# A change to a kernel

A Trainium2 kernel in Tile. Each change is traced through the code before it is run; then its result is given, and at the end why.

## The inputs

From the reference program:

~~~python
kernel_name = 'mk_gnn_ffn_d2_gnn_r16_6a7632'
~~~

The reference program's inputs, by name, type and shape:

~~~text
x: float32 [3125, 256]
src: int32 [50000]
dst: int32 [50000]
L0_gnn_W: float32 [256, 512]
L0_gnn_b: float32 [256]
L0_ffn_Wg: float32 [8, 256]
L0_ffn_bg: float32 [8]
L0_ffn_W1: float32 [8, 1024, 256]
L0_ffn_b1: float32 [8, 1024]
L0_ffn_W2: float32 [8, 256, 1024]
L0_ffn_b2: float32 [8, 256]
L1_gnn_W1: float32 [256, 256]
L1_gnn_W2: float32 [256, 256]
L1_gnn_b: float32 [256]
L1_ffn_router_w: float32 [8, 256]
L1_ffn_w1: float32 [8, 256, 256]
L1_ffn_b1: float32 [8, 256]
L1_ffn_w2: float32 [8, 256, 256]
L1_ffn_b2: float32 [8, 256]
~~~

## The kernel

This version passes the check below. Parts that the changes do not touch are left out, as marked.

~~~python
from contextlib import ExitStack
import concourse.bass as bass
import concourse.tile as tile
from concourse import mybir
from concourse.masks import make_identity
from concourse._compat import with_exitstack
F32 = mybir.dt.float32
F16 = mybir.dt.float16
BF16 = mybir.dt.bfloat16
I32 = mybir.dt.int32
AF = mybir.ActivationFunctionType
OP = mybir.AluOpType
AX = mybir.AxisListType
P = 128
D = 256
N = 3125
T = (N + P - 1) // P
LAST = N - (T - 1) * P
# ... lines 19 to 28 left out
KC = 416
NE = 8
H = 1024
HC = H // P
KD = D // P
EPS = 1e-5
# ... lines 35 to 41 stand in the diff
def tokens(h):
    t0, t1 = HALVES[h]
    return min(t1 * P, N) - t0 * P
def extra(h):
    each = tokens(h) - UNITS[h] * P
    return max(min(-(-each // (SX * P)) * m, (2 * tokens(h) - m * (UNITS[h] * P - SX * P + 1)) // (SX * P))
               for m in range(1, NE + 1))
assert max(extra(h) for h in range(2)) <= XS
W = 4
GT = P // W
GW = (T * GT + P - 1) // P
# ... lines 53 to 56 left out
def groups(n, size, first=0):
    return [(a, min(a + size, n)) for a in range(first, n, size)]
def run(steps):
    while True:
        try:
            next(steps)
        except StopIteration as end:
            return end.value
# ... lines 65 to 71 left out
def gnn_ffn_kernel(ctx: ExitStack, tc: tile.TileContext, x, src_a, src_d, dst_d, dst_row,
# ... lines 73 to 76 left out
    const = ctx.enter_context(tc.tile_pool(name="const", bufs=1))
    keep = ctx.enter_context(tc.tile_pool(name="keep", bufs=1))
    small = ctx.enter_context(tc.tile_pool(name="small", bufs=2))
    psum = ctx.enter_context(tc.tile_pool(name="psum", bufs=2, space=PSUM))
    dram = ctx.enter_context(tc.tile_pool(name="dram", bufs=1, space=bass.MemoryType.DRAM))
    def bank(shape, dtype, tag, bufs=2):
        return psum.tile(shape, dtype, tag=tag, name=tag, bufs=bufs)
    ENGINES = {mybir.EngineType.PE, mybir.EngineType.DVE, mybir.EngineType.Activation,
               mybir.EngineType.Pool, mybir.EngineType.SP}
    in_order = ExitStack()
    in_order.enter_context(tc.manual_schedule(engines=ENGINES))
    X = keep.tile([P, T, D], F32)
# ... lines 89 to 94 left out
    iota_i = const.tile([P, KC], I32)
    nc.gpsimd.iota(iota_i, pattern=[[1, KC]], base=0, channel_multiplier=0)
    ident = const.tile([P, P], F32)
    make_identity(nc, ident)
    lanei = const.tile([P, 1], I32)
    nc.gpsimd.iota(lanei, pattern=[[0, 1]], base=0, channel_multiplier=1 << 12)
    wexp = const.tile([P, GP], I32)
    nc.gpsimd.iota(wexp, pattern=[[8, GP]], base=3, channel_multiplier=0)
    nodei = const.tile([P, T], I32)
# ... lines 104 to 109 stand in the diff
                            pattern=[[1, NE], [-1, NE]], channel_multiplier=0)
    upper = const.tile([P, P], F32)
    nc.gpsimd.memset(upper, 1.0)
    nc.gpsimd.affine_select(out=upper, in_=upper, compare_op=OP.is_gt, fill=0.0, base=0,
                            pattern=[[1, P]], channel_multiplier=-1)
    eps = const.tile([P, 1], F32)
    nc.vector.memset(eps, EPS)
    zero_b = const.tile([P, 2 * D], BF16)
# ... lines 118 to 122 left out
    fi = keep.tile([P, nf], I32)
    nc.vector.memset(fi, 1 << 20)
    iota_f = const.tile([P, KC], F32)
    iota_h = const.tile([P, KC], F16)
    iota_b = const.tile([P, P], BF16)
    before = const.tile([P, NE, NE], BF16)
    upper_b = const.tile([P, P], BF16)
    tile1 = const.tile([P, T, 2], BF16)
    ones_f = const.tile([P, P], F32)
# ... lines 132 to 137 stand in the diff
        nc.vector.tensor_copy(iota_f, iota_i)
        nc.vector.tensor_copy(iota_h, iota_i)
        nc.vector.tensor_copy(iota_b, iota_i[:, :P])
        nc.vector.tensor_copy(before, before_f)
        nc.vector.tensor_copy(upper_b, upper)
        nc.vector.tensor_copy(tile1, iota_i[:, 1:T + 1, None].to_broadcast([P, T, 2]))
        nc.vector.memset(ones_f, 1.0)
# ... lines 145 to 150 stand in the diff
    fconst = of_first.enter_context(tc.tile_pool(name="fconst", bufs=1, side="right", reuse_waits="tile"))
    gWo = fconst.tile([P, KD, D + 2 * NE], F32)
    nc.scalar.dma_start(out=gWo[:, :, :D], in_=gW[:D, :].rearrange("(k p) o -> p k o", p=P))
# ... lines 154 to 159 left out
    fWgt = const.tile([P, KD, NE], F32)
# ... lines 161 to 174 left out
    rWt = const.tile([P, KD, NE], F32)
    nc.scalar.dma_start(out=rWt, in_=rW.rearrange("(k p) e -> p k e", p=P))
    wtab = dram.tile([NB, 2, P], I32, name="wtab")
    deg = keep.tile([P, T], F32)
    has = keep.tile([P, T], F32)
    nbr = keep.tile([P, T], I32)
    chunk = keep.tile([P, T], I32)
    def clear_steps(ytab):
        rows = ytab.shape[0]
        whole = rows // P
        cleared = ytab[:whole * P, :].rearrange("(p r) d -> p r d", p=P)
        for a, b in groups(whole, 8):
            nc.sync.dma_start(out=cleared[:, a:b, :], in_=zeros[:, None, :].to_broadcast([P, b - a, D]))
# ... lines 188 to 197 stand in the diff
    mvx = fconst.tile([P, T, 2], F32)
    dev = fconst.tile([P, T], F32)
    gates = fconst.tile([P, 2, NE], F32)
# ... lines 201 to 261 left out
    xp = of_norm.enter_context(tc.tile_pool(name="front", bufs=1, side="right", reuse_waits="tile"))
# ... lines 263 to 268 left out
    with tc.tile_pool(name="edges", bufs=2, reuse_waits="tile") as ep:
# ... lines 270 to 278 left out
        clears = [c for h in range(2) for c in (clear_steps(tabs1[h][1]),)]
# ... lines 280 to 377 left out
        last = ep.tile([P, T], F32, bufs=1)
# ... lines 379 to 381 left out
        group = ep.tile([P, T], I32, bufs=1)
# ... lines 383 to 400 left out
        assert not any(next(c, 1) is None for c in clears)
# ... lines 402 to 448 left out
        shape = [P, t1 - t0, NE]
        mine = pre[:, t0:t1]
        part = gp.tile([P, HALVES[0][1], NE], F32, name="part")[:, :t1 - t0]
# ... lines 452 to 460 left out
    def gate_of_norm(gp, t0, t1):
        shape = [P, t1 - t0, NE]
        mine = pre[:, t0:t1]
        part = gp.tile([P, HALVES[0][1], NE], F32, name="part")[:, :t1 - t0]
# ... lines 465 to 469 left out
    def store_rows(xtab, h, t0, t1, xn):
        first = HALVES[h][0]
        nc.sync.dma_start(out=xtab[(t0 - first) * P:(t1 - first) * P, :].rearrange("(t p) d -> p t d", p=P),
                          in_=xn[:, :t1 - t0, :])
    def rank_steps(rp, rank, score, a, b):
        shape = [P, rank.shape[1], NE, NE]
        beat = rp.tile(shape, BF16, name="top_beat")[:, a:b]
        tie = rp.tile(shape, BF16, name="top_tie")[:, a:b]
        mine = score[:, a:b, :, None].to_broadcast([P, b - a, NE, NE])
        other = score[:, a:b, None, :].to_broadcast([P, b - a, NE, NE])
        nc.vector.tensor_tensor(beat, other, mine, OP.is_gt)
        yield
        nc.vector.tensor_tensor(tie, other, mine, OP.is_equal)
        yield
        nc.vector.tensor_mul(tie, tie, before[:, None, :, :].to_broadcast([P, b - a, NE, NE]))
        nc.vector.tensor_add(beat, beat, tie)
        yield
# ... lines 487 to 494 stand in the diff
            self.lists = {}
        def column(self, c):
            for (a, b), lists in self.lists.items():
                if a <= c < b:
                    return [x[:, c - a:c - a + 1] for x in lists]
    class Scores:
        def __init__(self, rp, h, score=None):
            n = HALVES[h][1] - HALVES[h][0]
            self.rp, self.n = rp, n
            self.score = rp.tile([P, n, NE], F32, name="score") if score is None else score
            self.rank = rp.tile([P, n, NE], F32, name="top_rank")
            self.ex = rp.tile([P, n, NE], F32, name="ex")
        def exps(self):
            high = self.rp.tile([P, self.n], F32, name="high")
            nc.vector.tensor_reduce(high, self.score, AX.X, OP.max)
            nc.vector.tensor_tensor(self.ex, self.score, high[:, :, None].to_broadcast([P, self.n, NE]), OP.subtract)
            nc.scalar.activation(self.ex, self.ex, AF.Exp)
        def ranked(self, a, b):
            yield from rank_steps(self.rp, self.rank, self.score, a, b)
    def route(*args):
        r = Routed(adds=True)
        for _ in route_steps(r, *args):
            pass
        return r
    def route_steps(r, rp, h, pl, layer, sc=None):
        t0, t1 = HALVES[h]
        n = t1 - t0
        room = float(UNITS[h] * P)
        softmax_first = sc is None
        sc = sc or Scores(rp, h)
        best = rp.tile([P, n, NE], F32, name="best")
        sel = rp.tile([P, n, NE], F32, name="sel")
        if softmax_first:
            nc.vector.tensor_copy(sc.score, pl)
            sc.exps()
            total = rp.tile([P, n], F32, name="total")
            nc.vector.tensor_reduce(total, sc.ex, AX.X, OP.add)
            nc.vector.reciprocal(total, total)
# ... lines 533 to 540 stand in the diff
        selb = rp.tile([P, NE, n], BF16, name="selb")
        nc.vector.tensor_copy(selb, sel.rearrange("p t e -> p e t"))
        yield
        yield
        pp = bank([P, 2, NE, n], F32, "sa", 1)
# ... lines 546 to 572 left out
        r.last = keep.tile([P, NE], F32, tag=f"last{layer}{h}", name="last")
# ... lines 574 to 590 left out
        nc.vector.tensor_sub(one[1], sel, best)
        r.at = keep.tile([P, 2, n], F32, tag=f"at{layer}{h}", name="at")
        for i in range(2):
# ... lines 594 to 596 left out
            nc.vector.tensor_reduce(r.at[:, i, :], got, AX.X, OP.add)
        yield
        r.weight = keep.tile([P, 2, n], F32, tag=f"weight{layer}{h}", name="weight")
        if t1 == T:
# ... lines 601 to 607 stand in the diff
            yield
            yield
        comb = rp.tile([P, n, NE], F32, name="comb")
        nc.vector.scalar_tensor_tensor(comb, sc.rank, 1.5, sc.ex, OP.is_lt, OP.mult)
        total = rp.tile([P, n], F32, name="top_total")
        nc.vector.tensor_reduce(total, comb, AX.X, OP.add)
# ... lines 614 to 616 left out
        yield
        for i in range(2):
            got = rp.tile([P, n, NE], F32, name="got")
# ... lines 620 to 630 stand in the diff
        n = t1 - t0
        nl = c1 - c0
        ati = rp.tile([P, 2, n], I32, name="ati")
        nc.vector.tensor_copy(ati, r.at)
# ... lines 635 to 688 left out
        take = keep.tile([P, nl], I32, tag=f"take{layer}{h}{c0}", name="take")
        whole = rp.tile([P, nl], I32, name="whole")
# ... lines 691 to 706 left out
        r.done = True
    def extra_sets(rp, h, r, layer):
        past = rp.tile([1, XS, NE], F32, name="xpast")
        nc.vector.tensor_tensor(past, iota_f[0:1, :XS, None].to_broadcast([1, XS, NE]),
                                r.last[0:1, None, :].to_broadcast([1, XS, NE]), OP.is_ge)
        who = rp.tile([1, XS], F32, name="who")
        nc.vector.tensor_reduce(who, past, AX.X, OP.add)
        r.expert = keep.tile([1, XS], I32, tag=f"expert{layer}{h}", name="expert")
        nc.vector.tensor_scalar(r.expert, who, float(NE - 1), None, OP.min)
        for _ in list_steps(r, rp, h, layer, FIXED[h], FIXED[h] + XS * SX):
            pass
    def score_steps(sp, h, t0, t1, pl, Wt, xtab, also=None, kept=None, queue=nc.sync):
        first = HALVES[h][0]
        mv = norm_stats(lambda t: X[:, t, :], list(range(t0, t1)), "x")
        yield
        xn = kept if kept is not None else sp.tile([P, 5 if t1 - t0 > 1 else 1, D], F32, name="xn5" if t1 - t0 > 1 else "xn1")
        for t in range(t0, t1):
            normed(xn[:, t - t0, :], X[:, t, :], mv, t - t0)
            if also:
                also(t, xn[:, t - t0, :])
        yield
        yield
        for a, b in groups(t1 - t0, 2):
            pt = bank([P, 2, KD, P], F32, "tr")
            for i in range(a, b):
                for k in range(KD):
                    nc.tensor.transpose(pt[:, i - a, k, :], xn[:, i, k * P:(k + 1) * P], ident)
            hT = sp.tile([P, 2, KD, P], F32, name="hT2", bufs=2)
            nc.scalar.copy(hT[:, :b - a], pt[:, :b - a])
            yield
            yield
            for i in range(a, b):
                for k in range(KD):
                    nc.tensor.matmul(pl[:, t0 + i - first, :], hT[:, i - a, k, :], Wt[:, k, :],
                                     start=(k == 0), stop=(k == KD - 1))
        if kept is None:
            queue.dma_start(out=xtab[(t0 - first) * P:(t1 - first) * P, :].rearrange("(t p) d -> p t d", p=P),
                            in_=xn[:, :t1 - t0, :])
        return xn
    def alone(dma, table, fresh=False):
        group = f"{table.name}{fresh}"
        tc.declare_no_dep(dma.ins, group=group, reason="other rows of the table")
        tc.add_to_no_dep_group(group, dma.ins)
    def sums_of(h, e, x):
        return f"out {h} {e} {x}"
    def fixed(h):
        return [(h, e, None) for e in range(NE)]
    def extras_of(h):
        return [(h, None, x) for x in range(XS)]
    def load_weights(fp, weights, nh, e, got, part):
        W1, b1, W2, b2 = weights
        if part == 0:
            w1 = fp.tile([P, KD, nh * P], F32, name="w1")
            nc.sync.dma_start(out=w1, in_=W1[e].rearrange("e (k p) h -> p (e k) h", p=P))
            bt = fp.tile([P, 1, nh], F32, name="bt", bufs=3)
            nc.sync.dma_start(out=bt, in_=b1[:, e, :])
            got += [w1, bt]
        else:
            w2 = fp.tile([P, nh, D], F32, name="w2")
            nc.sync.dma_start(out=w2, in_=W2[e].rearrange("e (c p) d -> p (e c) d", p=P))
# ... lines 767 to 774 stand in the diff
        who, turned = {}, {}
        taken = {}
        at = [0, 0]
        loads, gathers = [], []
        def units(k):
            h, e, x = sets[k]
            return (UNITS[h] * e, UNITS[h]) if x is None else (FIXED[h] + SX * x, SX)
        def slot():
            for b in beside:
                next(b, None)
        def expert(k):
# ... lines 786 to 788 left out
            if (h, x) not in who:
                mine = [i for g, _, i in sets if g == h and i is not None]
                _, regs = nc.values_load_multi_w_load_instructions(
# ... lines 792 to 796 left out
        def load(k, part):
            if k < len(sets) and len(loaded.setdefault(k, [])) == 2 * part:
                load_weights(fp, weights, nh, expert(k), loaded[k], part)
        for k, (h, e, x) in enumerate(sets):
            c, n = units(k)
            if routed[h].by_place:
                loads.append((k, h, c, n))
            else:
                gathers += [(k, h, c + j) for j in range(n)]
        def take(most, ahead=3):
            while loads and loads[0][0] < len(turned) + ahead and routed[loads[0][1]].done:
                k, h, c, n = loads.pop(0)
# ... lines 809 to 817 stand in the diff
                taken.setdefault(k, []).append(g)
                at[0] += 1
                most -= 1
        def turn(k):
            if k < len(sets):
                n = units(k)[1]
                while len(taken.get(k, ())) < n:
                    take(1)
                if k or nh > 2:
                    turned[k] = fp.tile([P, KD, max(UNITS) * P], F32, name="xs", bufs=1)
                for i in range(KD):
                    px = bank([P, max(UNITS), P], F32, "tr")
# ... lines 830 to 832 left out
                if not routed[sets[k][0]].by_place:
                    at[1] += n
        with tc.manual_schedule(engines=ENGINES):
# ... lines 836 to 849 stand in the diff
                    now[0] = k
                c0, n = units(k)
                w1, bt, w2, b2t = loaded[k]
                hid = first if nh == 2 and k == 0 else fp.tile([P, nh, max(UNITS) * P], F32, name="hid",
                                                               bufs=2 if nh == 2 else 1)
                for c in range(nh):
                    ph = bank([P, max(UNITS) * P], F32, "big")
# ... lines 857 to 866 left out
                slot()
                for j in range(n):
                    py = bank([P, D], F32, "y")
                    for c in range(nh):
                        nc.tensor.matmul(py, hid[:, c, j * P:(j + 1) * P], w2[:, c, :],
                                         start=(c == 0), stop=(c == nh - 1))
                        if c % 2 and c < nh - 1:
                            slot()
                    y = fp.tile([P, D], F32, name="y", bufs=4 if nh > 2 else 10)
                    nc.vector.tensor_add(y, py, b2t)
# ... lines 877 to 892 stand in the diff
                    slot()
                load(k + lead, 1)
            for b in beside:
                for _ in b:
                    pass
    def results(fp, h, ytab, t0, t1, bufs=2):
        first = HALVES[h][0]
        y2 = fp.tile([P, 2, 2, D], F32, name="y2", bufs=bufs)
        whole = min(t1, T - 1)
        if whole > t0:
            nc.sync.dma_start(out=y2[:, :whole - t0],
                              in_=ytab[2 * (t0 - first) * P:2 * (whole - first) * P, :]
                              .rearrange("(t p i) d -> p t i d", p=P, i=2))
        if t1 == T:
            nc.sync.dma_start(out=y2[:LAST, T - 1 - t0],
                              in_=ytab[2 * (T - 1 - first) * P:, :].rearrange("(p i) d -> p i d", i=2))
        return y2
    def combine(h, weight, y2, t0, t):
        n = P if t < T - 1 else LAST
        i0 = t - HALVES[h][0]
        for i in range(2):
            nc.vector.scalar_tensor_tensor(X[:n, t, :], y2[:n, t - t0, i, :], weight[:n, i, i0:i0 + 1],
                                           X[:n, t, :], OP.mult, OP.add)
    def combine_all(fp, h, r, ytab, over):
        for t0, t1 in groups(HALVES[h][1], 2, HALVES[h][0]):
# ... lines 918 to 930 stand in the diff
    some_in = keep.tile([P, T], F32)
    qs = keep.tile([P, GW * P, 2], BF16)
    cs = keep.tile([P, GW * P, 2], BF16)
    def windows():
        with tc.tile_pool(name="windows", bufs=1, reuse_waits="tile") as wp:
# ... lines 936 to 938 left out
            nc.gpsimd.iota(firsti, pattern=[[W, GW * P]], base=0, channel_multiplier=0)
            first = wp.tile([P, GW * P], F16)
# ... lines 941 to 1012 left out
        for _ in range(8):
# ... lines 1014 to 1024 left out
    def count_edges(hp, t0, t1):
# ... lines 1026 to 1039 left out
        for _ in range(4):
            yield
        for i in range(2 * t0, 2 * t1):
# ... lines 1043 to 1045 left out
            if i % 2 == 0:
                at = hp.tile([P, T, P], BF16, name="at")
            g0 = i % 2 * n
            for g in range(0, n, 4):
                pa = bank([P, 4, T, W], F32, "sb" if g % 8 else "sa", 1)
                for j in range(4):
                    nc.tensor.matmul(pa[:, j], hq[:, g + j, :], hc[:, g + j, :], start=True, stop=True)
                nc.scalar.copy(at[:, :, W * (g0 + g):W * (g0 + g + 4)].rearrange("p i (g w) -> p i g w", w=W),
                               pa.rearrange("p g i w -> p i g w"))
                yield
            if i % 2:
                nc.scalar.dma_start(out=atab[t], in_=at.rearrange("p i d -> p (i d)"))
    weights1 = (fW1, fb1, fW2, fb2)
    weights2 = (mw1, mb1, mw2, mb2)
    tabs2 = [tables(h, 2, not h) for h in range(2)]
    placed = dram.tile([FIXED[1] * P, D], F32, name="placed")
    routed1 = [None, Routed()]
    into = keep.tile([P, GW, W], F32)
    mv2 = keep.tile([P, T, 2], F32)
    with tc.tile_pool(name="ffn", bufs=2, reuse_waits="tile") as fp:
        n = HALVES[0][1]
        others = list(range(n, T))
        of_edges = ExitStack()
        eb = of_edges.enter_context(tc.tile_pool(name="edge_rows", bufs=8, reuse_waits="tile"))
        er = {}
        gp_route = ExitStack()
        with tc.tile_pool(name="gnn", bufs=2, reuse_waits="tile") as gp:
# ... lines 1073 to 1093 left out
            rp = gp_route.enter_context(tc.tile_pool(name="route", bufs=1, reuse_waits="tile"))
# ... lines 1095 to 1141 left out
        def first_layer_rest():
            with tc.tile_pool(name="gnn_b", bufs=2, reuse_waits="tile") as gp:
# ... lines 1144 to 1170 left out
                for t0, t1 in spans:
# ... lines 1172 to 1187 left out
                    store_rows(tabs1[1][0], 1, t0, t1, xn)
                    yield
        def beside_first():
            yield from first_layer_rest()
            of_edges.close()
            with tc.tile_pool(name="route", bufs=1, reuse_waits="tile") as rp:
                sc = Scores(rp, 1, pre[:, n:])
                yield from sc.ranked(0, T - n)
                yield from route_steps(routed1[1], rp, 1, None, 1, sc)
# ... lines 1197 to 1203 stand in the diff
                    yield
                for c in clears:
                    for _ in c:
                        pass
            while now[0] <= NE:
                yield
            yield from combine_and_split(0)
        of_first.close()
        kp = ctx.enter_context(tc.tile_pool(name="parts", bufs=1, side="right", reuse_waits="tile"))
        cp = ctx.enter_context(tc.tile_pool(name="comb1", bufs=2, side="right", reuse_waits="tile"))
        stats = kp.tile([P, T, 2], F32)
        parts = kp.tile([P, T, 3, D], BF16)
        def combine_and_split(h):
            for t0, t1 in groups(HALVES[h][1], 2, HALVES[h][0]):
                y2 = results(cp, h, tabs1[h][1], t0, t1)
# ... lines 1219 to 1254 left out
        now = [0]
# ... lines 1256 to 1294 left out
        for t in range(t0, t1):
            nc.vector.scalar_tensor_tensor(X[:, t, :], emb[:, t - t0, :], sq[:, t - t0, :],
                                           X[:, t, :], OP.mult, OP.add)
# ... lines 1298 to 1316 stand in the diff
        gp = finishing.enter_context(tc.tile_pool(name="prod", bufs=1, reuse_waits="tile"))
        sp = finishing.enter_context(tc.tile_pool(name="score2", bufs=1, reuse_waits="tile"))
        with tc.tile_pool(name="ahead2", bufs=2, reuse_waits="tile") as ap2:
            at = {}
            def load(t):
                if t % 8 < 6:
                    at[t] = ap.tile([P, T, P], BF16, name="at")
                else:
                    at[t] = ap2.tile([P, T, P], BF16, name="at2")
                nc.sync.dma_start(out=at[t].rearrange("p i d -> p (i d)"), in_=atab[t])
# ... lines 1327 to 1331 left out
            spans = [g for a, b in HALVES for g in groups(b, 5, a)]
            state = {}
            def finish_steps(t, s):
                t0, t1 = next(g for g in spans if g[0] <= t < g[1])
                if t == t0:
                    state["emb"] = gp.tile([P, 5, D], F32, name="emb", bufs=1)
                    state["sq"] = gp.tile([P, 5, 1], F32, name="sq", bufs=2)
# ... lines 1339 to 1341 left out
                yield from dense_steps(gp, t, s, feat, some_in[:, t:t + 1], state["emb"][:, i, :],
                                       state["sq"][:, i, :])
                if t < t1 - 1:
                    return
                yield from unit_steps(state["emb"], state["sq"], t0, t1)
                h = int(t0 >= HALVES[1][0])
                if t0 == HALVES[h][0]:
                    state["pl"] = bank([P, HALVES[h][1] - t0, NE], F32, "sb", 1)
                queue = nc.scalar if t1 < T else nc.sync
                xn = yield from score_steps(sp, h, t0, t1, state["pl"], rWt, tabs2[h][0], plus_normed,
# ... lines 1352 to 1358 stand in the diff
                    state["place"] = gp.tile([P, 2, t1], I32, name="place")
            due = []
            def place_steps(rp, t0, t1, xn):
# ... lines 1362 to 1373 stand in the diff
                nc.vector.tensor_scalar(sel, rank, 1.5, None, OP.is_lt)
                if t1 == T:
                    nc.vector.tensor_scalar(sel[:, n - 1, :], sel[:, n - 1, :], real, None, OP.mult)
                    nc.vector.tensor_scalar(one[0][:, n - 1, :], one[0][:, n - 1, :], real, None, OP.mult)
                selb = rp.tile([P, NE, n], BF16, name="selb")
                nc.vector.tensor_copy(selb, sel.rearrange("p t e -> p e t"))
                nc.vector.tensor_sub(one[1], sel, one[0])
                yield
                yield
                pp = bank([P, 2, NE, n], F32, "tr")
# ... lines 1384 to 1398 left out
                for i in range(2):
                    got = rp.tile([P, n, NE], F32, name="got")
                    nc.vector.tensor_mul(got, one[i], place.rearrange("p e t -> p t e"))
                    nc.vector.tensor_reduce(to[:, i, :], got, AX.X, OP.add)
# ... lines 1403 to 1408 left out
                for t in range(n):
                    yield
                    for i in range(2):
                        alone(nc.gpsimd.indirect_dma_start(
                            out=placed, in_=xn[:, t, :], in_offset=None,
                            out_offset=bass.IndirectOffsetOnAxis(ap=toi[:, i, t:t + 1], axis=0),
                            bounds_check=FIXED[1] * P - 1, oob_is_err=False), placed)
            def dispatch(t0, t1):
                place = state["place"][:, :, t0:t1]
                tc.keep_in_program_order(nc.vector.tensor_copy(place, routed2[0].at[:, :, t0:t1]))
                for t in range(t0, t1):
                    for i in range(2):
                        alone(nc.gpsimd.indirect_dma_start(
                            out=tabs2[0][0], in_=state["kept"][:, t, :], in_offset=None,
                            out_offset=bass.IndirectOffsetOnAxis(ap=place[:, i, t - t0:t - t0 + 1], axis=0)),
                            tabs2[0][0])
            state["kept"] = gp.tile([P, HALVES[0][1], D], F32, name="kept")
            pairs = groups(T, 2)
            for n, batch in enumerate([pairs[:4]] + [[p] for p in pairs[4:]]):
# ... lines 1428 to 1448 left out
                for a, b in batch:
                    for t in range(a, b):
                        if t == T - 1:
                            last = sums[a][:, 0, :]
                            continue
                        run(finish_steps(t, sums[a][:, t - a, :]))
                        if due and t < T - 2:
                            with tc.tile_pool(name="place", bufs=1, reuse_waits="tile") as rp:
                                run(place_steps(rp, *due.pop()))
                        first = 2 * (t - HALVES[1][0])
                        if 0 <= first < HALVES[0][1]:
                            dispatch(first, first + 2)
        aheads.close()
        fp = aheads.enter_context(tc.tile_pool(name="ffn2", bufs=3, side="right", reuse_waits="tile"))
        def beside_third():
            yield from finish_steps(T - 1, last)
            with tc.tile_pool(name="place", bufs=1, reuse_waits="tile") as rp:
                for one in due:
# ... lines 1467 to 1509 stand in the diff
                    with tc.tile_pool(name="route4", bufs=1, reuse_waits="tile") as rp:
                        extra_sets(rp, h, routed2[h], 2)
                    experts(fp, extras_of(h), routed2, tabs2, weights2, KD, AF.Gelu)
    def to_the_end_by_edges():
        with tc.tile_pool(name="ffn", bufs=2, reuse_waits="tile") as fp:
            combine_all(cp, 1, routed1[1], tabs1[1][1], False)
            for h in range(2):
                with tc.tile_pool(name="route4", bufs=1, reuse_waits="tile") as rp:
                    extra_sets(rp, h, routed1[h], 1)
                experts(fp, extras_of(h), routed1, tabs1, weights1, HC, AF.Relu, fresh=True)
                combine_all(cp, h, routed1[h], tabs1[h][1], True)
        with tc.tile_pool(name="sorted", bufs=1) as op:
# ... lines 1522 to 1524 left out
            with tc.tile_pool(name="sort", bufs=1) as sp:
                def work(tag, dtype, n=CD):
                    return sp.tile([P, KC], dtype, tag=tag, name=tag)[:, :n]
# ... lines 1528 to 1627 left out
            with tc.tile_pool(name="gnn2", bufs=1) as gp:
# ... lines 1629 to 1642 left out
                for k0, k1 in groups(NK, GK):
                    _, at = nc.values_load_multi_w_load_instructions(
                        dtile[0:1, k0:k1], engines=[mybir.EngineType.DVE], min_val=0, max_val=T - 1,
                        skip_runtime_bounds_check_because="a count of tiles, held to T - 1")
                    for k in range(k0, k1):
# ... lines 1648 to 1655 left out
                        into = acc[:, bass.ds(at[k - k0], 1), :]
                        nc.vector.tensor_add(into, into, ps[:, None, :])
                for t0, t1 in groups(T, 5):
# ... lines 1659 to 1661 left out
                    nc.vector.tensor_scalar(some[:, :t1 - t0], acc[:, t0:t1, D:], 0.5, None, OP.is_gt)
                    for t in range(t0, t1):
                        i = t - t0
# ... lines 1665 to 1684 stand in the diff
        to_the_end()
    with fits_all.Else():
        to_the_end_by_edges()
# ... lines 1688 to 1715 left out
def kernel(**inputs):
# ... lines 1717 to 1721 left out
    for name, a in _layout({k: np.asarray(v) for k, v in inputs.items()}).items():
        a = np.ascontiguousarray(a)
        arrays[f"in_{name}"] = a
        args.append(nc.dram_tensor(f"in_{name}", a.shape, mybir.dt.from_np(a.dtype), kind="ExternalInput").ap())
    args.append(nc.dram_tensor("out", [N, D], F32, kind="ExternalOutput").ap())
# ... lines 1727 to 1730 left out
~~~

## The check

Each version is built for the chip and then run in the instruction-level simulator with its race detector on. The run must end, and the outputs must be finite and agree with the reference within bounds. A version can fail by a data race, a semaphore race, a deadlock, NaN or inf, wrong values, a read of memory that it has not written, or a refusal by the build. The simulator fills memory that was never written with NaN and refuses most reads of bytes that still belong to an earlier tile. Tile gives a tile its slot at its first write; tiles of one tag take their slots in the order in which the code first writes them, while other ready work may be reordered; a deadlock over slots is found when the kernel is built.

## Change 1, to the kernel above

~~~diff
--- before.py
+++ after.py
@@ -35,7 +35,6 @@
 assert NK <= KC
 HALVES = ((0, 14), (14, T))
 UNITS = (4, 3)
-LATE = HALVES[0][1] - UNITS[1]
 FIXED = [NE * u for u in UNITS]
 SX = 2
 XS = 10
@@ -104,6 +103,8 @@
     nc.gpsimd.iota(nodei, pattern=[[P, T]], base=0, channel_multiplier=1)
     rowi = const.tile([P, 2], I32)
     nc.gpsimd.iota(rowi, pattern=[[1, 2]], base=0, channel_multiplier=2)
+    upwardi = const.tile([P, NE], I32)
+    nc.gpsimd.iota(upwardi, pattern=[[-1, NE]], base=NE, channel_multiplier=0)
     before_f = const.tile([P, NE, NE], F32)
     nc.gpsimd.memset(before_f, 1.0)
     nc.gpsimd.affine_select(out=before_f, in_=before_f, compare_op=OP.is_gt, fill=0.0, base=0,
@@ -132,6 +133,7 @@
     ones_b = const.tile([P, 1], BF16)
     all_b = const.tile([P, P], BF16)
     row2 = const.tile([P, 2], F32)
+    upward = const.tile([P, NE], F32)
     real = const.tile([P, 1], F32)
     node = const.tile([P, T], F32)
     def constants():
@@ -145,6 +147,7 @@
         nc.vector.memset(ones_b, 1.0)
         nc.vector.memset(all_b, 1.0)
         nc.vector.tensor_copy(row2, rowi)
+        nc.vector.tensor_copy(upward, upwardi)
         nc.vector.tensor_scalar(real, row2[:, 0:1], float(2 * LAST), None, OP.is_lt)
         nc.vector.tensor_copy(node, nodei)
     of_first = ExitStack()
@@ -188,10 +191,10 @@
             yield
         if rows > whole * P:
             nc.sync.dma_start(out=ytab[whole * P:, :], in_=zeros[:rows - whole * P, :])
-    def tables(h, layer, by_place=False):
+    def tables(h, layer, by_place=False, adds=False):
         rows = (FIXED[h] + XS * SX if by_place else HALVES[h][1] - HALVES[h][0]) * P
         return (dram.tile([rows, D], F32, name=f"xtab{layer}{h}{int(by_place)}"),
-                dram.tile([2 * tokens(h), D], F32, name=f"ytab{layer}{h}") if layer == 1 or by_place else None)
+                dram.tile([2 * tokens(h), D], F32, name=f"ytab{layer}{h}") if not adds else None)
     tabs1 = [tables(h, 1) for h in range(2)]
     etab = dram.tile([CD, 2, P], F32, name="etab")
     ztab = dram.tile([T * P, D + NE], F32, name="ztab")
@@ -487,8 +490,9 @@
         nc.vector.tensor_reduce(rank[:, a:b], beat, AX.X, OP.add)
         yield
     class Routed:
-        def __init__(self, by_place=False, part=T, adds=False):
+        def __init__(self, by_place=False, part=T, adds=False, by_expert=False):
             self.by_place = by_place
+            self.by_expert = by_expert
             self.adds = adds
             self.part = part
             self.done = False
@@ -533,8 +537,16 @@
             nc.vector.tensor_mul(sc.ex, sc.ex, total[:, :, None].to_broadcast([P, n, NE]))
             yield
             yield from rank_steps(rp, sc.rank, sc.ex, 0, n)
-        nc.vector.tensor_scalar(best, sc.rank, 0.5, None, OP.is_lt)
         nc.vector.tensor_scalar(sel, sc.rank, 1.5, None, OP.is_lt)
+        if r.by_expert:
+            back = rp.tile([P, n, NE], F32, name="back")
+            lowest = rp.tile([P, n], F32, name="lowest")
+            nc.vector.tensor_tensor(back, sel, upward[:, None, :].to_broadcast([P, n, NE]), OP.mult)
+            nc.vector.tensor_reduce(lowest, back, AX.X, OP.max)
+            nc.vector.tensor_tensor(best, back, lowest[:, :, None].to_broadcast([P, n, NE]), OP.is_equal)
+            yield
+        else:
+            nc.vector.tensor_scalar(best, sc.rank, 0.5, None, OP.is_lt)
         if t1 == T:
             nc.vector.tensor_scalar(sel[:, n - 1, :], sel[:, n - 1, :], real, None, OP.mult)
             nc.vector.tensor_scalar(best[:, n - 1, :], best[:, n - 1, :], real, None, OP.mult)
@@ -601,7 +613,7 @@
             none = rp.tile([P, 1], F32, name="none")
             nc.vector.tensor_scalar(none, real, -float(1 << 15), float(1 << 15), OP.mult, OP.add)
             nc.vector.tensor_scalar(r.at[:, :, n - 1], r.at[:, :, n - 1], none, None, OP.add)
-        if layer == 1:
+        if not r.adds:
             yield from list_steps(r, rp, h, layer, 0, FIXED[h])
         if not softmax_first:
             sc.exps()
@@ -620,11 +632,11 @@
             nc.vector.tensor_mul(got, one[i], comb)
             nc.vector.tensor_reduce(r.weight[:, i, :], got, AX.X, OP.add)
             yield
-        if layer == 1:
+        if r.adds:
+            yield from list_steps(r, rp, h, layer, 0, FIXED[h])
+        elif layer == 1:
             r.weight_x = keep.tile([P, 2, n], F32, tag=f"weightx{h}", name="weight_x")
             nc.vector.scalar_tensor_tensor(r.weight_x, r.at, FIXED[h] * P - 0.5, r.weight, OP.is_gt, OP.mult)
-        else:
-            yield from list_steps(r, rp, h, layer, 0, FIXED[h])
         yield
     def list_steps(r, rp, h, layer, c0, c1):
         t0, t1 = HALVES[h]
@@ -767,8 +779,8 @@
             b2t = fp.tile([P, D], F32, name="b2t", bufs=3)
             nc.sync.dma_start(out=b2t, in_=b2[e, :].to_broadcast([P, D]))
             got += [w2, b2t]
-    def experts(fp, sets, routed, tabs, weights, nh, act, beside=(), fresh=False, early=0, loaded=None,
-                now=None, room=8):
+    def experts(fp, sets, routed, tabs, weights, nh, act, beside=(), fresh=False, loaded=None, now=None,
+                apart=None):
         lead = 2 if nh > 2 else 3
         beside = list(beside)
         loaded = {} if loaded is None else loaded
@@ -809,9 +821,9 @@
                 g = fp.tile([P, max(UNITS), D], F32, name="rows", bufs=4)
                 nc.sync.dma_start(out=g[:, :n], in_=tabs[h][0][c * P:(c + n) * P, :].rearrange("(j p) d -> p j d", p=P))
                 taken[k] = [g[:, i, :] for i in range(n)]
-            while most and gathers and routed[gathers[0][1]].done and at[0] < at[1] + room:
+            while most and gathers and routed[gathers[0][1]].done and at[0] < at[1] + 8:
                 k, h, c = gathers.pop(0)
-                g = fp.tile([P, D], F32, name="g", bufs=room)
+                g = fp.tile([P, D], F32, name="g", bufs=8)
                 nc.gpsimd.indirect_dma_start(
                     out=g, out_offset=None, in_=tabs[h][0],
                     in_offset=bass.IndirectOffsetOnAxis(ap=routed[h].column(c)[0], axis=0))
@@ -836,14 +848,12 @@
             if nh == 2:
                 turned[0] = fp.tile([P, KD, max(UNITS) * P], F32, name="xs", bufs=1)
                 first = fp.tile([P, nh, max(UNITS) * P], F32, name="hid", bufs=2)
-            for _ in range(early):
-                slot()
             take(units(0)[1], 1)
             for k in range(lead):
                 load(k, 0)
                 load(k, 1)
                 if k == 0:
-                    take(room)
+                    take(8)
             turn(0)
             for k, (h, e, x) in enumerate(sets):
                 if now is not None:
@@ -877,16 +887,18 @@
                     to = routed[h].column(c0 + j)
                     into = bass.IndirectOffsetOnAxis(ap=to[1], axis=0)
                     if not routed[h].adds:
-                        alone(nc.gpsimd.indirect_dma_start(
+                        dma = nc.gpsimd.indirect_dma_start(
                             out=tabs[h][1], out_offset=into, in_=y, in_offset=None,
-                            bounds_check=2 * tokens(h) - 1, oob_is_err=False), tabs[h][1], fresh)
+                            bounds_check=2 * tokens(h) - 1, oob_is_err=False)
+                        alone(dma, tabs[h][1], fresh)
+                        if apart and k == len(sets) - 1:
+                            tc.declare_no_dep(dma.ins, group=apart, reason="other rows")
                     else:
                         nc.scalar.activation(y, y, AF.Identity, scale=to[2])
                         dma = nc.gpsimd.indirect_dma_start(
                             out=out, out_offset=into, in_=y, in_offset=None,
                             bounds_check=N - 1, compute_op=OP.add)
-                        for group in (sums_of(h, e, x), "stores"):
-                            tc.declare_no_dep(dma.ins, group=group, reason="other rows")
+                        tc.declare_no_dep(dma.ins, group=sums_of(h, e, x), reason="other rows")
                         tc.add_to_no_dep_group(sums_of(h, e, x), dma.ins)
                     if nh > 2 or j % 2:
                         take(1)
@@ -918,13 +930,12 @@
             y2 = results(fp, h, ytab, t0, t1)
             for t in range(t0, t1):
                 combine(h, r.weight_x if over else r.weight, y2, t0, t)
-    def store(t0, t1, queue):
+    def store(t0, t1):
         whole = min(t1, T - 1)
         if whole > t0:
-            yield queue.dma_start(out=out[t0 * P:whole * P, :].rearrange("(t p) d -> p t d", p=P),
-                                  in_=X[:, t0:whole, :])
+            nc.sync.dma_start(out=out[t0 * P:whole * P, :].rearrange("(t p) d -> p t d", p=P), in_=X[:, t0:whole, :])
         if t1 == T:
-            yield queue.dma_start(out=out[(T - 1) * P:, :], in_=X[:LAST, T - 1, :])
+            nc.sync.dma_start(out=out[(T - 1) * P:, :], in_=X[:LAST, T - 1, :])
     atab = dram.tile([T, P, T * P], BF16, name="atab")
     itab = dram.tile([GW * P, W], F32, name="itab")
     missed = keep.tile([1, 1], F32)
@@ -1197,7 +1208,7 @@
             yield from windows()
             with tc.tile_pool(name="onehots", bufs=2, reuse_waits="tile") as hp:
                 yield from total_in(hp, into)
-                clears = [c for table in (*tabs2[0], placed) for c in (clear_steps(table),)]
+                clears = [c for table in (tabs2[0][0], tabs2[0][1], tabs2[1][1]) for c in (clear_steps(table),)]
                 for i, _ in enumerate(count_edges(hp, 0, T)):
                     if i % 10 == 9 and clears and next(clears[0], 0) == 0:
                         clears.pop(0)
@@ -1298,19 +1309,18 @@
     def plus_normed(t, xn):
         nc.gpsimd.tensor_add(X[:, t, :], X[:, t, :], xn)
     spares = []
-    def spare_rows():
+    def spare_rows(pool):
         spares.clear()
         for h in range(2):
-            each = keep.tile([P, FIXED[h] + XS * SX], I32, tag=f"spare{h}", name="spare")
-            base = (LATE if h else HALVES[1][0]) * P
+            each = pool.tile([P, FIXED[h] + XS * SX], I32, name=f"spare{h}", bufs=1)
+            base = HALVES[1 - h][0] * P
             nc.gpsimd.iota(each[:, :FIXED[h]].rearrange("p (e u) -> p e u", e=NE), pattern=[[0, NE], [P, UNITS[h]]],
                            base=base, channel_multiplier=1)
             nc.gpsimd.iota(each[:, FIXED[h]:].rearrange("p (e u) -> p e u", e=XS), pattern=[[0, XS], [P, SX]],
                            base=base, channel_multiplier=1)
             spares.append(each)
     def to_the_end():
-        routed2 = [Routed(True, 4), Routed(True, adds=True)]
-        spare_rows()
+        routed2 = [Routed(True, 3), Routed(True, by_expert=True)]
         aheads = ExitStack()
         ap = aheads.enter_context(tc.tile_pool(name="ahead", bufs=6, side="right", reuse_waits="tile"))
         finishing = ExitStack()
@@ -1352,7 +1362,6 @@
                                             state["kept"][:, t0:t1, :] if h == 0 else None, queue)
                 if h == 1:
                     due.append((t0, t1, xn))
-                    list(store(t0, t1, queue))
                 if h == 0 and t1 == HALVES[0][1]:
                     with tc.tile_pool(name="route2", bufs=1, reuse_waits="tile") as rp:
                         run(route_steps(routed2[0], rp, 0, state["pl"], 2))
@@ -1362,12 +1371,13 @@
                 a, n = t0 - HALVES[1][0], t1 - t0
                 room = float(UNITS[1] * P)
                 if a == 0:
+                    state["scores"] = Scores(keep, 1)
                     state["next"] = gp.tile([P, NE], F32, name="next")
                     nc.vector.tensor_scalar(state["next"], iota_f[:, :NE], room, None, OP.mult)
-                score_ = rp.tile([P, n, NE], F32, name="score")
-                nc.vector.tensor_copy(score_, state["pl"][:, a:a + n, :])
-                rank = rp.tile([P, n, NE], F32, name="rank")
-                yield from rank_steps(rp, rank, score_, 0, n)
+                sc = state["scores"]
+                nc.vector.tensor_copy(sc.score[:, a:a + n], state["pl"][:, a:a + n, :])
+                yield from rank_steps(rp, sc.rank, sc.score, a, a + n)
+                rank = sc.rank[:, a:a + n]
                 one = [rp.tile([P, n, NE], F32, name=name) for name in ("best", "second")]
                 nc.vector.tensor_scalar(one[0], rank, 0.5, None, OP.is_lt)
                 sel = rp.tile([P, n, NE], F32, name="sel")
@@ -1467,43 +1477,73 @@
                     yield from place_steps(rp, *one)
             finishing.close()
             with tc.tile_pool(name="route3", bufs=1, reuse_waits="tile") as rp:
-                yield from route_steps(routed2[1], rp, 1, state["pl"], 2)
+                yield from route_steps(routed2[1], rp, 1, None, 2, state["scores"])
+        def one_result(pool, t0, t1, i):
+            first = HALVES[1][0]
+            y1 = pool.tile([P, t1 - t0, D], F32, name=f"result{i}_{t0}")
+            whole = min(t1, T - 1)
+            ytab = tabs2[1][1]
+            dmas = [nc.sync.dma_start(out=y1[:, :whole - t0],
+                                      in_=ytab[2 * (t0 - first) * P:2 * (whole - first) * P, :]
+                                      .rearrange("(t p i) d -> p t i d", p=P, i=2)[:, :, i, :])]
+            if t1 == T:
+                dmas.append(nc.sync.dma_start(out=y1[:LAST, T - 1 - t0],
+                                              in_=ytab[2 * (T - 1 - first) * P:, :]
+                                              .rearrange("(p i) d -> p i d", i=2)[:, i, :]))
+            return y1, dmas
         def beside_fourth():
             while now2[0] <= NE:
                 yield
+            pools.append(lasts.enter_context(tc.tile_pool(name="last", bufs=1, reuse_waits="tile")))
             with tc.tile_pool(name="behind", bufs=1, reuse_waits="tile") as zp:
-                spans = groups(LATE, 2) + groups(HALVES[0][1], 2, LATE)
+                spans = groups(HALVES[0][1], 2)
                 ahead = []
-                for i, (t0, t1) in enumerate(spans):
-                    while len(ahead) < min(4, len(spans) - i):
-                        ahead.append(results(zp, 0, tabs2[0][1], *spans[i + len(ahead)], 4))
-                    if i == 0:
-                        for _ in range(10):
+                for k in range(NE + 1, 2 * NE):
+                    while now2[0] < k:
+                        yield
+                    due_now, ahead = ahead, []
+                    for t0, t1 in [spans.pop(0) for _ in range(min(len(spans), 2 if k == NE + 1 else 1))]:
+                        ahead.append((t0, t1, results(zp, 0, tabs2[0][1], t0, t1, 4)))
+                    if k == 2 * NE - 1:
+                        for t0, t1 in last_spans:
+                            y1s.append(one_result(pools[0], t0, t1, 0))
+                            for dma in y1s[-1][1]:
+                                tc.add_to_no_dep_group("first results", dma.ins)
+                    yield
+                    for t0, t1, y2 in due_now:
+                        for t in range(t0, t1):
+                            combine(0, routed2[0].weight, y2, t0, t)
                             yield
-                    y2 = ahead.pop(0)
+                        store(t0, t1)
+                        yield
+                assert not spans and not ahead
+        now2, y1s, pools, lasts = [0], [], [], ExitStack()
+        last_spans = groups(T, 3, HALVES[1][0])
+        experts(fp, fixed(0) + fixed(1), routed2, [tabs2[0], (placed, tabs2[1][1])], weights2, KD, AF.Gelu,
+                [beside_third(), beside_fourth()], now=now2, apart="first results")
+        with tc.manual_schedule(engines=ENGINES):
+            for i in range(2):
+                if i:
+                    y1s = [one_result(pools[0], t0, t1, 1) for t0, t1 in last_spans]
+                for (t0, t1), (y1, _) in zip(last_spans, y1s):
                     for t in range(t0, t1):
-                        combine(0, routed2[0].weight, y2, t0, t)
-                        yield
-                    if t0 < LATE:
-                        for dma in store(t0, t1, nc.sync):
-                            for e in range(NE):
-                                tc.declare_no_dep(dma.ins, group=sums_of(1, e, None), reason="other rows")
-                            tc.add_to_no_dep_group("stores", dma.ins)
-                    yield
-                    yield
-        now2 = [0]
-        experts(fp, fixed(0) + fixed(1), routed2, [tabs2[0], (placed, None)], weights2, KD, AF.Gelu,
-                [beside_third(), beside_fourth()], now=now2)
-        list(store(LATE, HALVES[0][1], nc.sync))
+                        n, c = P if t < T - 1 else LAST, t - HALVES[1][0]
+                        nc.vector.scalar_tensor_tensor(X[:n, t, :], y1[:n, t - t0, :],
+                                                       routed2[1].weight[:n, i, c:c + 1], X[:n, t, :],
+                                                       OP.mult, OP.add)
+                    if i:
+                        store(t0, t1)
         over = small.tile([1, 1], F32, name="over2")
         nc.vector.tensor_add(over, routed2[0].over, routed2[1].over)
         over_i = small.tile([1, 1], I32, name="over_i")
         nc.vector.tensor_copy(over_i, over)
+        lasts.close()
         aheads.close()
         more = nc.values_load(over_i[0:1, 0:1], min_val=0, max_val=2 * XS,
                               skip_runtime_bounds_check_because="extra sets of two halves")
         with tc.If(more > 0):
             with tc.tile_pool(name="ffn2", bufs=3, reuse_waits="tile") as fp:
+                spare_rows(fp)
                 routed2[1].by_place = False
                 for h in range(2):
                     routed2[h].adds = True
@@ -1665,20 +1705,21 @@
                         run(dense_steps(gp, t, acc[:, t, :D], feat[:, t, :], some[:, i, :], emb[:, i, :],
                                         sq[:, i, :]))
                     run(unit_steps(emb, sq, t0, t1))
-        tabs2 = [tables(h, 2) for h in range(2)]
-        spare_rows()
-        routed2 = []
-        for h, (a, b) in enumerate(HALVES):
-            with tc.tile_pool(name="score2", bufs=2, reuse_waits="tile") as sp, tc.tile_pool(name="route2", bufs=1, reuse_waits="tile") as rp:
-                pl = bank([P, b - a, NE], F32, "sb", 1)
-                for t0, t1 in groups(b, 5, a):
-                    run(score_steps(sp, h, t0, t1, pl, rWt, tabs2[h][0], plus_normed))
-                    list(store(t0, t1, nc.sync))
-                routed2.append(route(rp, h, pl, 2))
-                extra_sets(rp, h, routed2[h], 2)
-        with tc.tile_pool(name="ffn2", bufs=3, reuse_waits="tile") as fp:
-            for h in range(2):
-                experts(fp, fixed(h) + extras_of(h), routed2, tabs2, weights2, KD, AF.Gelu)
+        tabs2 = [tables(h, 2, adds=True) for h in range(2)]
+        with tc.tile_pool(name="spares", bufs=1, reuse_waits="tile") as pool:
+            spare_rows(pool)
+            routed2 = []
+            for h, (a, b) in enumerate(HALVES):
+                with tc.tile_pool(name="score2", bufs=2, reuse_waits="tile") as sp, tc.tile_pool(name="route2", bufs=1, reuse_waits="tile") as rp:
+                    pl = bank([P, b - a, NE], F32, "sb", 1)
+                    for t0, t1 in groups(b, 5, a):
+                        run(score_steps(sp, h, t0, t1, pl, rWt, tabs2[h][0], plus_normed))
+                        store(t0, t1)
+                    routed2.append(route(rp, h, pl, 2))
+                    extra_sets(rp, h, routed2[h], 2)
+            with tc.tile_pool(name="ffn2", bufs=3, reuse_waits="tile") as fp:
+                for h in range(2):
+                    experts(fp, fixed(h) + extras_of(h), routed2, tabs2, weights2, KD, AF.Gelu)
     other = nc.values_load(unfit_i[0:1, 0:1], min_val=0, max_val=E + 2 * XS,
                            skip_runtime_bounds_check_because="edges and sets that do not fit")
     with tc.If(other == 0) as fits_all:
~~~

### Trace

1. The hunks in order.
- `LATE` is removed; `upwardi`/`upward` ([P, 8]) are added.
- `tables` gains `adds`, and `ytab` now exists unless `adds`.
- `Routed` gains `by_expert`, and `route_steps` gets a new `best`. Two `layer == 1` tests become tests of `r.adds`.
- `experts` loses `early` and `room` and gains `apart`; the last set's scatters get `declare_no_dep` against the group `"first results"`.
- `store` no longer yields its DMAs.
- `clears` swaps `placed` for `tabs2[1][1]`.
- `spare_rows` takes a pool and is called later.
- `routed2[1]` stops adding. `Scores(keep, 1)` carries the ranks.
- `one_result`, the pool `last` and a final combine read half 1's `ytab`.
- The edge path passes `adds=True` and uses a `spares` pool.

2. `upward`. The iota has base 8 and step -1, so it holds 8, 7, ..., 1. `back = sel * upward` has two positive entries per token, and their maximum belongs to the lower expert index. `is_equal` against `lowest` picks exactly that expert, because the zeros cannot equal a positive maximum. The multiply by `real` for the last tile follows for both `sel` and `best`, and `one[1]` is formed by `nc.vector.tensor_sub(one[1], sel, best)`. `upward` is written in `constants()` beside `row2`, from a const tile filled by the iota. This closes: values up to 8 are exact in F32.

3. `tables`. `tabs2 = [tables(h, 2, not h) ...]` gives half 0 a 6656-row xtab and a 3584-row ytab. Half 1 has N - 14*128 = 1333 tokens, so it gets an xtab of 11*128 rows and a ytab of 2666 rows. `tabs2[1][1]` is therefore a real tensor, and `(placed, tabs2[1][1])` is a legal pair. The clear of 2666 rows takes 20 whole groups of 128 plus 106 rows through `zeros[:rows - whole * P, :]`.

4. `Scores(keep, 1)` has n = 11. Each of `score`, `top_rank` and `ex` takes 11*8*4 = 352 bytes, which is small. The spans of half 1 start at 14, 19 and 24, so `a` is 0, 5 and 10 and `a + n` is 5, 10 and 11. `rank_steps` writes `rank[:, a:b]` for each span, so all 11 columns are written. `beside_third` runs the remaining `place_steps` before `route_steps(..., None, 2, state["scores"])`. With `sc` given, `pl` is not read. This closes.

5. The list order. With `adds` false, `list_steps` runs before the weights. The scatter branch for non-adding routes uses `to[1]` only, not `to[2]`. Whether the omitted list body touches `spares` for a non-adding layer-2 route cannot be settled, because those lines are left out. On the extras path `spare_rows(fp)` precedes `extra_sets`, and in the edge path it precedes `route`.

6. `apart`. Could last-set scatters collide with the early reads of result 0? The last set is h = 1, e = 7. With `best` being the lower of two experts, expert 7 is never `best`, so its results have i = 1 and go to the odd rows. `one_result(..., 0)` reads `[:, :, 0, :]`, the even rows. The reads are issued once `now2[0]` is 15, after experts 0 to 6 of half 1 have issued their scatters, and Tile still orders against those. The i = 1 reads are not in the group, so they wait for the last set. The suspicion closes by disjoint rows.

7. `beside_fourth`. There are seven spans. At k = 9 two are taken, and k = 10 to 14 take one each, so 2 + 5 = 7. At k = 15 the results of span 7 are combined. `assert not spans and not ahead` holds. At most two `y2` tiles are loaded together and their consumers follow, within four slots. If slots run out, the final drain in `experts` finishes the generator with `now2[0] = 15`. No cycle appears in the printed lines.

8. The final combine. `groups(T, 3, 14)` gives 14-17, 17-20, 20-23 and 23-25. For the last, `whole` is 24, so y1 column 0 is loaded whole and column 1 for `:LAST`; the combine uses `n = LAST` there. Pool `last` holds results for 11 tiles twice, 22 KiB per partition. The total of the pools cannot be formed from the printed lines.

9. `clears`. Earlier, `clears` covered `(*tabs2[0], placed)`; now it covers `tabs2[0][0]`, `tabs2[0][1]` and `tabs2[1][1]`. Who then writes all of `placed`? It is `dram.tile([FIXED[1] * P, D])`, with FIXED[1] = 24, so 3072 rows. The printed writer is the scatter in `place_steps`, `out=placed, in_=xn[:, t, :]`, two rows per token. Half 1 has 1333 real tokens, so there are at most 2666 distinct rows. At least 406 rows stay unwritten, even with no expert overflowing. Padding tokens of the last tile are masked from `sel` by `real`.

10. Are those rows read? `routed2[1]` is `Routed(True, by_expert=True)`, so `by_place` is true and `loads` gets (k, 1, c, n) for every expert. `take` executes `in_=tabs[h][0][c * P:(c + n) * P, :]` with `tabs[1][0] = placed`, c = 3e and n = 3. The first trip reads rows 0-383, a middle trip (e = 4) rows 1536-1919, and the last rows 2688-3071. Together the eight loads cover all 3072 rows, the 406 or more unwritten ones included.

11. Would it be harmless, since results of empty slots may be dropped by `bounds_check=2 * tokens(h) - 1`? That protects only the final scatter. Before it, the rows pass the DMA into `rows`, the PE transpose, the matmuls and Gelu. The simulator fills unwritten bytes with NaN, so NaN is on the way on every schedule. The check also counts a read of memory never written. The old `placed` clear was the printed line that covered these rows. A clear in an omitted line cannot be excluded, but none is printed.

12. Weighing. The routing order, disjoint result rows and loop counts close. Space, the use of `spares` in the list body, and unseen callers of `experts` stay open. The fault met on every schedule is the load of `placed` rows that nothing has written. It is met at the first load of an expert of half 1 with a free slot, before Gelu or any output. The forecast is a read of unwritten memory, with NaN downstream as the nearest alternative label.

Verdict before the run: it reads memory that it has not written, or goes out of bounds (chance of passing: 17 in 100).

### Result

The version produced NaN or inf.

~~~text
NonfiniteError: placed_1196 has 29696 nan elements, 30.208333333333332%
~~~

## Trying a fix

Steps 9 and 10 found it. The message's 29696 NaN elements are 116 rows of 256, and 30.208333333333332% of 98304 elements, one 384-row load of `placed`. The repair restores `placed` to `clears` beside the new `tabs2[1][1]`, since real empty slots must be finite.

~~~diff
--- before.py
+++ after.py
@@ -1209,5 +1209,5 @@
             with tc.tile_pool(name="onehots", bufs=2, reuse_waits="tile") as hp:
                 yield from total_in(hp, into)
-                clears = [c for table in (tabs2[0][0], tabs2[0][1], tabs2[1][1]) for c in (clear_steps(table),)]
+                clears = [c for table in (*tabs2[0], placed, tabs2[1][1]) for c in (clear_steps(table),)]
                 for i, _ in enumerate(count_edges(hp, 0, T)):
                     if i % 10 == 9 and clears and next(clears[0], 0) == 0:
~~~

All 3072 rows of `placed` get zeros before the scatters, so slots without a token load finite data. The printed loop drains any remaining clears, so a fourth table needs no new count or SBUF tile. What remains is a fault hidden behind the first: the early reads of result 0 beside the last set's scatters, or wrong values in the final combine. The rows there look disjoint, so passing is likely. Chance of passing: 88 in 100.

The patched version passed the check.

The pass bears out the cause: with every row of `placed` cleared, no NaN or later fault shows in the check; the patched version was not run on a chip. It cures the fault by defining the loaded rows and gives up only the saved clear of `placed`, while `tabs2[1][1]` stays cleared.

## Why change 1 failed

Every row that an expert loads must have been written, and the simulator fills unwritten memory with NaN; both rest on the code and the check. Before the change, `(*tabs2[0], placed)` cleared the rows that no token's scatter fills.

On a chip these rows would hold leftover bytes. Whether their results are all dropped rests on left-out list lines, so harm is unclear (not run).

The trace in hindsight. Steps 9 and 10 decided it and hold. The check reported the fault as NaN, the nearest alternative label in step 12.

Step 7 is false in "At most two `y2` tiles are loaded together": at k = 10 the two due tiles are still uncombined when the third is loaded, so three are held, still within four slots.

Step 11's doubt about a clear in an omitted line is settled by the failing run: none covered all of those rows. Steps 5 and 8 left the list body and pool space open because lines are left out; the patched version passing with those lines settles both for the check.

To carry over. When a change drops a table from a list of clears, compare the rows its scatters can fill with the rows its later block loads read; a bound on the final scatter does not protect the load.
